# A change to a kernel

A Trainium2 kernel in Tile for eight cores. Each change is traced through the code before it is run; then its result is given, and at the end why.

## The inputs

From the reference program:

~~~python
kernel_name = 'mk_adj_ffn_d1_adj_r2_e188a3'
~~~

The reference program's inputs, by name, type and shape, before any split over the cores:

~~~text
x: bfloat16 [3327, 128]
adj: bfloat16 [3327, 3327]
L0_gnn_gat_W: bfloat16 [3, 128, 128]
L0_gnn_gat_a: bfloat16 [3, 256, 1]
L0_gnn_edge_Wih: bfloat16 [384, 128]
L0_gnn_edge_Whh: bfloat16 [384, 128]
L0_gnn_edge_bih: bfloat16 [384]
L0_gnn_edge_bhh: bfloat16 [384]
L0_gnn_node_Wih: bfloat16 [384, 128]
L0_gnn_node_Whh: bfloat16 [384, 128]
L0_gnn_node_bih: bfloat16 [384]
L0_gnn_node_bhh: bfloat16 [384]
L0_ffn_gamma: bfloat16 [128]
L0_ffn_beta: bfloat16 [128]
L0_ffn_Wr: bfloat16 [128, 8]
L0_ffn_br: bfloat16 [8]
L0_ffn_W1: bfloat16 [8, 128, 256]
L0_ffn_b1: bfloat16 [8, 256]
L0_ffn_W2: bfloat16 [8, 256, 128]
L0_ffn_b2: bfloat16 [8, 128]
~~~

## The kernel

This version passes the check below. Parts that the changes do not touch are left out, as marked.

~~~python
import concourse.bass as bass
from concourse import mybir
from concourse.masks import make_identity
from contextlib import ExitStack
F32 = mybir.dt.float32
BF = mybir.dt.bfloat16
FP = mybir.dt.float16
I32 = mybir.dt.int32
AF = mybir.ActivationFunctionType
ALU = mybir.AluOpType
AX = mybir.AxisListType
N = 3327
R = 416
DUP = 2912
T = 26
PR = 104
G4 = 4
D = 128
Q = 32
W = 80.0
S0 = 5.0
MAGIC = 12582912.0
EPS = 1e-5
def input_shard_spec():
    return {}
def general(tc, ins, out):
# ... lines 27 to 29 left out
    NT, C, NP = 26, 128, 3328
    with ExitStack() as ctx:
        sb = ctx.enter_context(tc.tile_pool(name="gsb", bufs=1))
        ps = ctx.enter_context(tc.tile_pool(name="gps", bufs=1, space=bass.MemoryType.PSUM))
        dr = ctx.enter_context(tc.tile_pool(name="gdr", bufs=1, space=bass.MemoryType.DRAM))
        def T_(shape, dt, name):
            return sb.tile(shape, dt, name="g_" + name)
        idf = T_([128, 128], F32, "idf")
        make_identity(nc, idf[:])
        idb = T_([128, 128], BF, "idb")
        nc.vector.tensor_copy(out=idb[:], in_=idf[:])
        NI = T_([128, 128], BF, "NI")
# ... lines 42 to 44 left out
        pA = ps.tile([128, 512], F32, name="g_pA")
        pB = ps.tile([128, 512], F32, name="g_pB")
        pC = ps.tile([128, 512], F32, name="g_pC")
        pD = ps.tile([128, 512], F32, name="g_pD")
# ... lines 49 to 62 left out
        def transpose(dst, src, rows=128):
            m = src.shape[1]
            nc.tensor.transpose(pA[0:m, 0:rows], src, idf[0:rows, 0:rows])
            nc.vector.tensor_copy(out=dst, in_=pA[0:m, 0:rows])
# ... lines 67 to 78 left out
        WT = T_([128, 3, 128], F32, "WT")
# ... lines 80 to 90 left out
        smT = T_([128, 36], F32, "smT")
# ... lines 92 to 137 left out
        E6 = dr.tile([6, NP], F32, name="g_E6")
        Ar = T_([128, NP], BF, "Ar")
        AT = T_([128, NT, 128], F32, "AT")
        PT = T_([128, NT, 128], F32, "PT")
        MT = T_([128, NT, 128], F32, "MT")
# ... lines 143 to 147 left out
        def load_rows(i):
            r0 = nc.s_assert_within(i * 128 - (i + 7) // 32, 0, N - 128)
            nc.gpsimd.dma_start(out=Ar[:, 0:N], in_=adj[bass.ds(r0, 128), :])
            w = Ar[:, bass.ds(r0, 128)]
            nc.vector.tensor_tensor(out=w, in0=w, in1=NI[:], op=ALU.mult)
            for t in range(NT):
                pt = (pA, pB)[t % 2][:].bitcast(BF)[:, 0:128]
                nc.tensor.transpose(pt, Ar[:, t * 128:(t + 1) * 128], idb[:])
                nc.vector.tensor_copy(out=AT[:, t, :], in_=pt)
            return r0
# ... lines 158 to 187 left out
        xnT = T_([128, 128], F32, "xnT")
# ... lines 189 to 198 left out
        def gru(k, sup, first):
# ... lines 200 to 217 left out
            if first:
                nc.vector.tensor_tensor(out=so[:], in0=gr[:, 2, :], in1=gr[:, 3, :], op=ALU.add)
            else:
                nc.vector.tensor_tensor(out=so[:], in0=so[:], in1=gr[:, 2, :], op=ALU.add)
                nc.vector.tensor_tensor(out=so[:], in0=so[:], in1=gr[:, 3, :], op=ALU.add)
        with tc.For_i(0, NT, 1) as i:
# ... lines 224 to 229 left out
            for t in range(NT):
                nc.tensor.matmul(pC[:, 0:128], lhsT=h[:, t, :], rhs=AT[:, t, :], start=(t == 0), stop=(t == NT - 1))
            nc.vector.tensor_copy(out=sT[0][:], in_=pC[:, 0:128])
            nc.vector.tensor_scalar(out=mp[:], in0=Ar[:], scalar1=0.0, scalar2=None, op0=ALU.is_gt)
            nc.vector.tensor_scalar(out=mm[:], in0=Ar[:], scalar1=0.0, scalar2=None, op0=ALU.is_lt)
            nc.vector.tensor_scalar(out=nb[:], in0=Ar[:], scalar1=0.0, scalar2=-9e15, op0=ALU.is_equal, op1=ALU.mult)
            for k in range(3):
                for s in range(2):
                    nc.gpsimd.dma_start(out=eb[:, s, :], in_=E6[3 * s + k:3 * s + k + 1, :].to_broadcast([128, NP]))
                nc.vector.tensor_tensor(out=att, in0=eb[:, 0, :], in1=mp[:], op=ALU.mult)
                nc.vector.tensor_tensor(out=tm, in0=eb[:, 1, :], in1=mm[:], op=ALU.mult)
# ... lines 241 to 243 left out
                nc.vector.tensor_scalar(out=att, in0=att, scalar1=mx[:], scalar2=None, op0=ALU.subtract)
                nc.scalar.activation(out=tm, in_=att, func=AF.Exp)
                nc.vector.tensor_reduce(out=sm1[:], in_=tm, axis=AX.X, op=ALU.add)
                nc.vector.reciprocal(out=sm1[:], in_=sm1[:])
# ... lines 248 to 269 left out
            nc.tensor.transpose(pA[:, 0:128], xn[:], idf[:])
            nc.vector.tensor_scalar(out=xnT[:], in0=pA[:, 0:128], scalar1=smT[:, 12:13], scalar2=smT[:, 13:14],
                                    op0=ALU.mult, op1=ALU.add)
            nc.vector.tensor_copy(out=xnb[:], in_=xnT[:])
            nc.tensor.matmul(pD[:, 256:264], lhsT=xnT[:], rhs=Wrf[:], start=True, stop=False)
            nc.tensor.matmul(pD[:, 256:264], lhsT=ones[:], rhs=br[:], start=False, stop=True)
            nc.vector.tensor_copy(out=lg[:], in_=pD[:, 256:264])
# ... lines 277 to 279 left out
            nc.vector.tensor_scalar(out=lg[:], in0=lg[:], scalar1=2.0, scalar2=ts[:], op0=ALU.mult, op1=ALU.subtract)
            nc.scalar.activation(out=wf[:], in_=lg[:], func=AF.Tanh, scale=0.5)
            nc.vector.tensor_scalar(out=wf[:], in0=wf[:], scalar1=0.5, scalar2=0.5, op0=ALU.mult, op1=ALU.add)
            nc.vector.tensor_tensor(out=wf[:], in0=wf[:], in1=mk[:], op=ALU.mult)
            for q in range(8):
                for c in range(2):
                    pt = (pA, pB)[c][:, 0:128]
                    nc.tensor.matmul(pt, lhsT=W1[:, q, c * 128:(c + 1) * 128], rhs=xnb[:], start=True, stop=True)
                    nc.scalar.activation(out=gl[:, c, :], in_=pt, func=AF.Gelu,
                                         bias=smT[:, 14 + 2 * q + c:15 + 2 * q + c])
                for c in range(2):
                    nc.tensor.matmul(pC[:, 0:128], lhsT=gl[:, c, :], rhs=W2[:, q, c, :], start=(c == 0), stop=False)
# ... lines 292 to 296 left out
def kernel(tc, ins, outs):
# ... lines 298 to 302 left out
    with ctx:
        dr = ctx.enter_context(tc.tile_pool(name="dr", bufs=1, space=bass.MemoryType.DRAM))
        sb = ctx.enter_context(tc.tile_pool(name="sb", bufs=1))
        wk = ctx.enter_context(tc.tile_pool(name="wk", bufs=2))
        def T_(shape, dt, name):
            return sb.tile(shape, dt, name=name)
        def row0(pid):
            return nc.s_assert_within(pid * R - (pid + 1) // 8, 0, N - R)
# ... lines 311 to 315 left out
        A = [T_([PR, 3328], BF, f"A{g}") for g in range(G4)]
# ... lines 317 to 323 left out
        nc.vector.memset(warm[:], 0.0)
        pid_s = nc.sync.partition_id()
        r0s = row0(pid_s)
        pid_v = nc.vector.partition_id()
# ... lines 328 to 330 left out
        for g in range(3):
            nc.vector.memset(A[g][:, DUP:DUP + 1], 0.0)
        nc.sync.dma_start(out=xo[:], in_=x[bass.ds(r0s, R), :].rearrange("(g p) d -> p g d", g=G4))
        def load_rows(g):
            nc.sync.dma_start(out=A[g][:, 0:DUP], in_=rows[:, g, 0:DUP])
            nc.sync.dma_start(out=A[g][:, DUP + 1:3328], in_=rows[:, g, DUP:3327])
        for g in range(3):
            load_rows(g)
        ones = T_([128, 1], BF, "ones")
        nc.gpsimd.memset(ones[:], 1.0)
        idb = T_([128, 128], BF, "idb")
        make_identity(nc, idb[:])
        idh = T_([128, 128], FP, "idh")
        nc.gpsimd.tensor_copy(out=idh[:], in_=idb[:])
        avg = T_([128, 128], F32, "avg")
        nc.gpsimd.memset(avg[:], 1.0 / 128)
        NI = T_([PR, PR], BF, "NI")
# ... lines 348 to 355 left out
        nc.gpsimd.iota(x7[:, 0, :, :], pattern=[[0, 3], [-1, Q]], base=int(S0), channel_multiplier=0,
                       allow_small_or_imprecise_dtypes=True)
        nc.gpsimd.affine_select(out=x7[:, 0, :, :], in_=x7[:, 0, :, :], compare_op=ALU.is_ge, fill=0.0, base=-6,
                                pattern=[[0, 3], [0, Q]], channel_multiplier=1)
        nc.gpsimd.affine_select(out=x7[:], in_=x7[:], compare_op=ALU.not_equal, fill=1.0, base=0,
                                pattern=[[-3, 2], [-1, 3], [0, Q]], channel_multiplier=1)
        x8 = T_([7, 99], BF, "x8")
        nc.gpsimd.tensor_copy(out=x8[:, 0:96], in_=x7[:, 0, :, :].rearrange("k h q -> k (h q)"))
        nc.gpsimd.tensor_copy(out=x8[:, 96:99], in_=x7[:, 1, :, 0])
        FT = T_([96, R], BF, "FT")
# ... lines 366 to 369 left out
        nc.vector.memset(dm1[:], 1.0)
        nc.scalar.activation(out=dmy[:, 0:1], in_=dm1[:], func=AF.Exp)
        AT = T_([128, T, R], BF, "AT")
        P = T_([128, T, R], BF, "P")
        h = T_([128, T, D], FP, "h")
        hown = T_([PR, G4, D], FP, "hown")
        hT = T_([128, R], FP, "hT")
        dn = T_([PR, G4], F32, "dn")
        pb = ctx.enter_context(tc.tile_pool(name="pb", bufs=1, space=bass.MemoryType.PSUM))
        B = [pb.tile([128, 512], F32, name=f"B{i}") for i in range(8)]
        turn = {"tp": 0, "mp": 0, "xe": 0}
        rings = {"tp": (0, 1, 2, 3), "mp": (5, 6), "xe": (7, 3, 5, 6, 4)}
        def bank(ring, dt):
            k = rings[ring][turn[ring] % len(rings[ring])]
            turn[ring] += 1
            return B[k][:] if dt == F32 else B[k][:].bitcast(dt)
        def tpt(dt=BF):
            return bank("tp", dt)
        def mpt():
            return bank("mp", F32)
        def xet(dt=F32):
            return bank("xe", dt)
        def fill(n, k, w=256):
            for _ in range(n):
                nc.tensor.matmul(B[k][:, 0:w], lhsT=warm[:, 0:128], rhs=warm[:, 0:w], start=True, stop=True)
        def ln_aggr(st, np_, nt, name):
            mv = sb.tile([np_, nt, 2], F32, name="mv_" + name)
            for g in range(nt):
                nc.vector.bn_aggr(out=mv[:, g, :], in_=st[:, g, :])
            return mv
        def rsqrt_steps(var, np_, nt, scale, eps, name):
            v = sb.tile([np_, nt], F32, name="v_" + name)
            ih = sb.tile([np_, nt], I32, name="ih_" + name)
            y = sb.tile([np_, nt], F32, name="y_" + name)
            a = sb.tile([np_, nt], F32, name="a_" + name)
            t = sb.tile([np_, nt], F32, name="t_" + name)
# ... lines 406 to 425 left out
        aT = T_([128, 6], BF, "aT")
        fill(8, 4)
        pt = tpt()
        for i in range(3):
            nc.tensor.transpose(pt[:, i * 128:(i + 1) * 128], Wg[:, i, :], idb[:])
        nc.tensor.transpose(pt[:, 384:390], sma[:], idb[0:6, 0:6])
        nc.scalar.copy(out=WgT[:], in_=pt[:, 0:384].rearrange("p (i m) -> p i m", i=3))
        nc.scalar.copy(out=aT[:], in_=pt[:, 384:390])
        fill(4, 4)
        vp = mpt()
        for i in range(3):
            nc.tensor.matmul(vp[:, i:i + 1], lhsT=WgT[:, i, :], rhs=aT[:, 2 * i:2 * i + 1], start=True, stop=True)
        vf = T_([128, 3], F32, "vf")
        nc.scalar.copy(out=vf[:], in_=vp[:, 0:3])
        pt = tpt()
        for g in range(G4):
            nc.tensor.transpose(pt[:, g * PR:(g + 1) * PR], xo[:, g, :], idb[0:PR, 0:PR])
        xoT = T_([128, G4, PR], BF, "xoT")
        nc.scalar.copy(out=xoT[:], in_=pt[:, 0:R].rearrange("p (g i) -> p g i", g=G4))
        vm = mpt()
        fill(2, 4)
        nc.tensor.matmul(vm[:, 0:3], lhsT=avg[:], rhs=vf[:], start=True, stop=True)
        fill(7, 4)
        BLK = ((0, 9), (9, 9), (18, 8))
        def win(g):
            w = A[g][:, bass.ds(pid_v * R + g * PR, PR)]
            nc.vector.tensor_tensor(out=w, in0=w, in1=NI[:], op=ALU.mult)
        ptv = {}
        def trans(g, b):
            t0, n = BLK[b]
            av = A[g][:].rearrange("r (j t) -> r t j", t=T)
            pv = tpt()[:, 0:n * PR].rearrange("p (k i) -> p k i", i=PR)
            for k in range(n):
                nc.tensor.transpose(pv[:, k, :], av[:, t0 + k, :], idb[0:PR, 0:PR])
            ptv[g, b] = pv
        def evac(g, b, eng):
            t0, n = BLK[b]
            dst = AT[:, t0:t0 + n, g * PR:(g + 1) * PR]
            if eng is nc.scalar:
                nc.scalar.copy(out=dst, in_=ptv.pop((g, b)))
            else:
                nc.vector.tensor_copy(out=dst, in_=ptv.pop((g, b)))
        def mask(g, b):
            t0, n = BLK[b]
            gs = slice(g * PR, (g + 1) * PR)
            nc.vector.tensor_scalar(out=P[:, t0:t0 + n, gs], in0=AT[:, t0:t0 + n, gs], scalar1=0.0, scalar2=None,
                                    op0=ALU.is_gt)
        sto = T_([PR, G4, 6], F32, "sto")
# ... lines 474 to 506 left out
        us = T_([PR, G4, 6], F32, "us")
        nc.scalar.copy(out=us[:], in_=up[0:PR, 0:24].rearrange("p (g k) -> p g k", k=6))
        evac(0, 0, nc.scalar)
        trans(0, 1)
        trans(0, 2)
        fill(2, 4)
        u = T_([PR, G4, 3], F32, "u")
        nc.vector.tensor_tensor(out=u[:], in0=us[:, :, 0:3], in1=us[:, :, 3:6], op=ALU.add)
        nc.vector.tensor_tensor(out=u[:], in0=u[:], in1=rstdo[:].unsqueeze(2).to_broadcast([PR, G4, 3]), op=ALU.mult)
        nc.vector.tensor_tensor(out=pk1[:, :, 9], in0=rstdo[:], in1=pk1[:, :, 8], op=ALU.subtract)
        nc.vector.tensor_copy(out=pk1[:, :, 0:3], in_=u[:])
# ... lines 518 to 534 left out
        def logits(g):
            gs = slice(g * PR, (g + 1) * PR)
            for t in range(T):
                c = t % 4
                nc.tensor.matmul(eps_[32 * c:32 * c + 32, gs], lhsT=u32[:, t, :], rhs=P[:, t, gs], start=(t < 4),
                                 stop=(t >= T - 4))
        def es_copy(lo, hi):
            nc.scalar.copy(out=es[:, lo:hi], in_=eps_[:, lo:hi])
        def logits2(g, e2):
            gs = slice(g * PR, (g + 1) * PR)
            nc.tensor.matmul(e2[0:PR, 3 * g:3 * g + 3], lhsT=es[:, gs], rhs=sel[:], start=True, stop=True)
        def mid1():
            evac(0, 2, nc.scalar)
        mid1()
        scr = dr.tile([16, T * 10], BF, name="scr")
        nc.sync.dma_start(out=scr[:].rearrange("a f -> (a f)").rearrange("(g p k) -> p g k", g=G4, k=10), in_=pk1[:])
        ua = T_([128, T, 10], BF, "ua")
        uf = ua[:].rearrange("p t k -> p (t k)")
# ... lines 553 to 568 left out
        mask(0, 2)
        fill(5, 4)
        evac(1, 2, nc.vector)
        nc.vector.memset(xsb[0:1, 0:1, 0:1], 0.0)
        nc.vector.memset(xsb[96:128, 25:26, 127:128], 0.0)
        nc.sync.dma_start(out=xsb[0:112], in_=x[0:2912, :].rearrange("(p t) d -> p t d", t=T))
        nc.sync.dma_start(out=xsb[112:128], in_=x[2911:3327, :].rearrange("(p t) d -> p t d", t=T))
        wraw = {}
        for nm in ("edge_Wih", "edge_Whh", "node_Wih", "node_Whh"):
            w = T_([128, 3, 128], BF, "raw_" + nm)
            nc.sync.dma_start(out=w[:], in_=ins[pre + nm].rearrange("(c n) k -> n c k", c=3))
            wraw[nm] = w
        for k, nm in enumerate(("edge_bih", "edge_bhh", "node_bih", "node_bhh")):
            nc.sync.dma_start(out=sm[3 * k:3 * k + 3, :], in_=ins[pre + nm].rearrange("(c n) -> c n", c=3))
        nc.sync.dma_start(out=sm[12:13, :], in_=ins["L0_ffn_gamma"].rearrange("(o d) -> o d", o=1))
        nc.sync.dma_start(out=sm[13:14, :], in_=ins["L0_ffn_beta"].rearrange("(o d) -> o d", o=1))
        nc.sync.dma_start(out=sm[14:30, :], in_=ins["L0_ffn_b1"].rearrange("e (c p) -> (e c) p", c=2))
        win(2)
        mask(1, 0)
# ... lines 588 to 592 left out
        mask(1, 1)
        fill(4, 4)
        evac(2, 2, nc.vector)
        win(3)
# ... lines 597 to 626 left out
        def norm(t, eng):
            if eng is nc.scalar:
                nc.scalar.activation(out=h[:, t, :], in_=xsb[:, t, :], func=AF.Identity, bias=nmr[:, t:t + 1],
                                     scale=rstd[:, t:t + 1])
            else:
                eng.tensor_scalar(out=h[:, t, :], in0=xsb[:, t, :], scalar1=mean[:, t:t + 1],
                                  scalar2=rstd[:, t:t + 1], op0=ALU.subtract, op1=ALU.mult)
# ... lines 634 to 636 left out
        def ah(lo, hi):
            for t in range(lo, hi):
                nc.tensor.matmul(nsp[:, 0:R], lhsT=h[:, t, :], rhs=AT[:, t, :], start=(t == 0), stop=(t == T - 1))
        ah(0, 4)
        e = T_([PR, G4, 3], F32, "e")
# ... lines 642 to 651 left out
        nc.vector.tensor_copy(out=pk[:, :, 0:3], in_=sM[:])
        nc.scalar.activation(out=pk[:, :, 3:6], in_=fr[:], func=AF.Exp)
        for t in range(14, 18):
            norm(t, nc.gpsimd)
# ... lines 656 to 663 left out
        nc.vector.memset(W1[0:1, 0:1, 0:1], 0.0)
        nc.sync.dma_start(out=W1[:], in_=ins["L0_ffn_W1"].rearrange("e d h -> d e h"))
        nc.sync.dma_start(out=W2[:], in_=ins["L0_ffn_W2"].rearrange("e (c p) d -> p e c d", c=2))
        nc.sync.dma_start(out=b2[:], in_=ins["L0_ffn_b2"][:, :])
        nc.sync.dma_start(out=Wr[:], in_=ins["L0_ffn_Wr"][:, :])
        nc.sync.dma_start(out=br[:], in_=ins["L0_ffn_br"].rearrange("(o e) -> o e", o=1))
        nc.sync.dma_start(out=xq[:], in_=x[bass.ds(r0s, R), :].rearrange("(p g) d -> p g d", g=G4))
        nc.sync.dma_start(out=dnb[:], in_=adj[:, :].flatten()[bass.ds(r0s * (N + 1), R, N + 1)].rearrange(
            "(p g) -> p g", g=G4))
        for t in range(18, T):
            norm(t, nc.gpsimd)
        smT = T_([128, 30], F32, "smT")
        wT = {}
        def wprep(nm):
            pt = tpt()
            for c in range(3):
                nc.tensor.transpose(pt[:, c * 128:(c + 1) * 128], wraw[nm][:, c, :], idb[:])
            w = T_([128, 3, 128], BF, "T_" + nm)
            nc.scalar.copy(out=w[:], in_=pt[:, 0:384].rearrange("p (c n) -> p c n", c=3))
            wT[nm] = w
        wprep("node_Wih")
        wprep("edge_Whh")
        wprep("node_Whh")
        wprep("edge_Wih")
        fill(4, 4)
        pt = tpt()
        nc.tensor.transpose(pt[:, 0:30], sm[:], idb[0:30, 0:30])
        nc.scalar.copy(out=smT[:], in_=pt[:, 0:30])
        bsum = T_([128, 2, 3], F32, "bsum")
        bh = T_([128, 2, 3], F32, "bh")
        bq = T_([128, 2], F32, "bq")
        nc.gpsimd.tensor_tensor(out=bsum[:, 0, :], in0=smT[:, 0:3], in1=smT[:, 3:6], op=ALU.add)
        nc.gpsimd.tensor_tensor(out=bsum[:, 1, :], in0=smT[:, 6:9], in1=smT[:, 9:12], op=ALU.add)
        nc.gpsimd.tensor_scalar(out=bh[:], in0=bsum[:], scalar1=0.5, scalar2=None, op0=ALU.mult)
        nc.gpsimd.tensor_scalar(out=bq[:, 0:1], in0=smT[:, 5:6], scalar1=0.5, scalar2=None, op0=ALU.mult)
        nc.gpsimd.tensor_scalar(out=bq[:, 1:2], in0=smT[:, 11:12], scalar1=0.5, scalar2=None, op0=ALU.mult)
        nc.gpsimd.tensor_copy(out=dn[:], in_=dnb[:])
        Wc = T_([128, 3, 384], FP, "Wc")
        hns = [T_([128, R], (F32, FP)[k], f"hn{k}") for k in range(2)]
        whalf = T_([128, 128], BF, "whalf")
        bnn = T_([128, 1], F32, "bnn")
        half = T_([128, 1], F32, "half")
        def wc_part(i):
            cp = tpt(F32)
            nc.tensor.matmul(cp[:, 0:384], lhsT=WgT[:, i, :], rhs=wT["node_Wih"][:].rearrange("m c n -> m (c n)"),
                             start=True, stop=True)
            nc.scalar.mul(out=Wc[:, i, :], in_=cp[:, 0:384], mul=1.0 / 3)
        def hn_part(k):
            ps = tpt(F32)
            nm = ("edge_Whh", "node_Whh")[k]
            nc.tensor.matmul(ps[:, 0:R], lhsT=wT[nm][:, 2, :], rhs=hT[:], start=True, stop=True)
            nc.scalar.activation(out=hns[k][:], in_=ps[:, 0:R], func=AF.Identity, bias=bq[:, k:k + 1], scale=0.5)
        def own_part():
            pt = tpt(FP)
            for g in range(G4):
                nc.tensor.transpose(pt[:, g * PR:(g + 1) * PR], hown[:, g, :], idh[0:PR, 0:PR])
            nc.scalar.copy(out=hT[:], in_=pt[:, 0:R])
        for g in range(G4):
            nc.scalar.activation(out=hown[:, g, :], in_=xo[:, g, :], func=AF.Identity, bias=nmo[:, g:g + 1],
                                 scale=rstdo[:, g:g + 1])
        Wrg = T_([128, 8], F32, "Wrg")
# ... lines 725 to 727 left out
        def router_const():
            nc.gpsimd.tensor_scalar(out=whalf[:], in0=wT["node_Whh"][:, 2, :], scalar1=0.5, scalar2=0.0, op0=ALU.mult,
                                    op1=ALU.add)
            nc.gpsimd.tensor_tensor(out=bnn[:], in0=smT[:, 8:9], in1=bq[:, 1:2], op=ALU.add)
            nc.gpsimd.memset(half[:], 0.5)
            nc.gpsimd.tensor_scalar(out=Wrg[:], in0=Wr[:], scalar1=smT[:, 12:13], scalar2=None, op0=ALU.mult)
            nc.gpsimd.tensor_copy(out=Wrh[:, 0:8], in_=Wrg[:])
            nc.gpsimd.tensor_tensor(out=Wrh[:, 8:16], in0=Wrg[:], in1=Wrh[:, 0:8], op=ALU.subtract)
            nc.gpsimd.tensor_copy(out=bt[:], in_=smT[:, 13:14])
            ps = tpt(F32)
            nc.tensor.matmul(ps[0:PR, 0:8], lhsT=bt[:].to_broadcast([128, PR]), rhs=Wr[:], start=True, stop=False)
            nc.tensor.matmul(ps[0:PR, 0:8], lhsT=ones1[:, 0:PR], rhs=br[:], start=False, stop=True)
            nc.scalar.copy(out=cbc[:], in_=ps[0:PR, 0:8])
        Gt = T_([128, T, 96], BF, "Gt")
        sp = [B[4], B[3]]
        rings["tp"] = (0, 1, 2)
        GB = ((0, 5), (5, 5), (10, 4), (14, 4), (18, 4), (22, 4))
        xps = {}
        def expand(b):
            t0, n = GB[b]
            xp = mpt()
            xpv = xp[:, 0:99 * n].rearrange("p (k c) -> p k c", c=99)
            for k in range(n):
                nc.tensor.matmul(xpv[:, k, :], lhsT=ev[:, t0 + k, :], rhs=x8[:], start=True, stop=True)
            gs_ = wk.tile([128, 5, 3], F32, name="gs_")
            nc.vector.tensor_copy(out=gs_[:, 0:n, :], in_=xpv[:, :, 96:99])
            nc.vector.scalar_tensor_tensor(
                out=Gt[:, t0:t0 + n, :].rearrange("p k (h q) -> p k h q", q=Q),
                in0=xpv[:, :, 0:96].rearrange("p k (h q) -> p k h q", q=Q), scalar=0.0,
                in1=gs_[:, 0:n, :].unsqueeze(3).to_broadcast([128, n, 3, Q]), op0=ALU.is_equal, op1=ALU.mult)
        def S_mm(gg, t0, n):
            for t in range(t0, t0 + n):
                for g in gg:
                    nc.tensor.matmul(sp[g // 2][0:PR, g % 2 * 96:(g % 2 + 1) * 96], lhsT=P[:, t, g * PR:(g + 1) * PR],
                                     rhs=Gt[:, t, :], start=(t == 0 and g == gg[0]), stop=(t == T - 1),
                                     skip_group_check=True)
# ... lines 764 to 785 left out
        GT = T_([96, T, 128], BF, "GT")
        i1b = iot1[0:PR].unsqueeze(1).to_broadcast([PR, 6, Q])
        def softmax_half(b):
            S = sp[b][0:PR, 0:192].rearrange("p (a q) -> p a q", q=Q)
            tq = wk.tile([PR, 6, Q], F32, name="tq")
            nc.vector.scalar_tensor_tensor(out=tq[:], in0=S, scalar=0.0, in1=i1b, op0=ALU.is_gt, op1=ALU.mult)
            qs = wk.tile([PR, 6], F32, name="qs")
            nc.vector.tensor_reduce(out=qs[:], in_=tq[:], axis=AX.X, op=ALU.max)
            nc.vector.tensor_tensor(out=tq[:], in0=tq[:], in1=qs[:].unsqueeze(2).to_broadcast([PR, 6, Q]),
                                    op=ALU.subtract)
            ee = wk.tile([PR, 6, Q], F32, name="ee")
            nc.scalar.activation(out=ee[:], in_=tq[:], func=AF.Exp, scale=W)
            nc.vector.tensor_tensor(out=tq[:], in0=ee[:], in1=S, op=ALU.mult)
            den = wk.tile([PR, 6], F32, name="den")
# ... lines 800 to 802 left out
            Fr = wk.tile([PR, 6, Q], BF, name="Fr")
            nc.vector.tensor_tensor(out=Fr[:], in0=ee[:], in1=den[:].unsqueeze(2).to_broadcast([PR, 6, Q]),
                                    op=ALU.mult)
            return Fr
        def softmax_out(b, Fr):
            pt = tpt()
            for g in range(2):
                nc.tensor.transpose(pt[0:96, g * PR:(g + 1) * PR],
                                    Fr[:, 3 * g:3 * g + 3, :].rearrange("p h q -> p (h q)"), idb[0:PR, 0:PR])
            dst = FT[:, 2 * PR * b:2 * PR * (b + 1)]
            (nc.vector.tensor_copy if b else nc.scalar.copy)(out=dst, in_=pt[0:96, 0:2 * PR])
        def gt_part(t0, eng):
            n = min(8, T - t0)
            pt = tpt()
            for k in range(n):
                nc.tensor.transpose(pt[0:96, k * 128:(k + 1) * 128], Gt[:, t0 + k, :], idb[:])
            (nc.scalar.copy if eng is nc.scalar else nc.vector.tensor_copy)(
                out=GT[:, t0:t0 + n, :], in_=pt[0:96, 0:n * 128].rearrange("q (k j) -> q k j", j=128))
        Fr0 = softmax_half(0)
# ... lines 822 to 835 left out
        ah(18, 22)
        nsT = T_([128, R], FP, "nsT")
        sw = T_([PR, G4 * 3], F32, "sw")
        wv = T_([PR, G4 * 3], BF, "wv")
# ... lines 840 to 846 left out
        def gate(ps, c, wh, xs, with_h):
            mm = [(wh[:, c, :], hT)] if with_h else []
            mm += [(wx(c), xx) for wx, xx in xs]
            for j, (l, r) in enumerate(mm):
                nc.tensor.matmul(ps[:, 0:R], lhsT=l, rhs=r[:], start=(j == 0), stop=(j == len(mm) - 1))
        xs_e = [(lambda c: wT["edge_Wih"][:, c, :], nsT)]
        er = T_([128, R], FP, "er")
        ez = T_([128, R], FP, "ez")
        en = T_([128, R], F32, "en")
        en2 = T_([128, R], F32, "en2")
        enb = T_([128, R], FP, "enb")
        def edge_part(k):
            if k == 0:
                nc.scalar.copy(out=nsT[:], in_=nsp[:, 0:R])
            elif k == 1:
                ps = B[0]
                gate(ps, 0, wT["edge_Whh"], xs_e, True)
                nc.scalar.activation(out=er[:], in_=ps[:, 0:R], func=AF.Tanh, bias=bh[:, 0, 0:1], scale=0.5)
                nc.gpsimd.tensor_scalar(out=er[:], in0=er[:], scalar1=1.0, scalar2=1.0, op0=ALU.mult, op1=ALU.add)
                nc.gpsimd.tensor_tensor(out=en2[:], in0=er[:], in1=hns[0][:], op=ALU.mult)
            elif k == 2:
                ps = B[1]
                gate(ps, 2, wT["edge_Whh"], xs_e, False)
                nc.scalar.activation(out=en[:], in_=ps[:, 0:R], func=AF.Identity, bias=smT[:, 2:3])
                nc.gpsimd.tensor_tensor(out=en[:], in0=en[:], in1=en2[:], op=ALU.add)
            elif k == 3:
                ps = B[2]
                gate(ps, 1, wT["edge_Whh"], xs_e, True)
                nc.scalar.activation(out=ez[:], in_=ps[:, 0:R], func=AF.Tanh, bias=bh[:, 0, 1:2], scale=0.5)
                nc.gpsimd.tensor_scalar(out=ez[:], in0=ez[:], scalar1=0.5, scalar2=0.5, op0=ALU.mult, op1=ALU.add)
        def negatives(lo, hi):
            for k in range(lo, hi, 2):
                nc.gpsimd.tensor_scalar(out=P[:, k:k + 2, PR:R], in0=AT[:, k:k + 2, PR:R], scalar1=0.0, scalar2=None,
                                        op0=ALU.min)
        def bad_sum(lo, hi):
            for t in range(lo, hi):
                if t < T:
                    nc.tensor.matmul(B[0][0:1, 0:R - PR], lhsT=ones[:], rhs=P[:, t, PR:R], start=(t == 0),
                                     stop=False, skip_group_check=True)
                else:
                    t -= T
                    nc.tensor.matmul(B[0][0:1, 0:256], lhsT=ones[0:PR], rhs=A[0][:, t * 256:(t + 1) * 256],
                                     start=False, stop=False, skip_group_check=True)
        eap = ctx.enter_context(tc.tile_pool(name="eap", bufs=10))
        acc = B[0:3]
        negs = iter(range(0, T, 2))
        def negative(n=1):
            for _ in range(n):
                k = next(negs, None)
                if k is not None:
                    negatives(k, k + 2)
# ... lines 898 to 900 left out
        def e_trio(t):
            Es = []
            for i in range(3):
                E = xet()
# ... lines 905 to 907 left out
            for i in (1, 0, 2):
                EA = eap.tile([128, R], FP, name="EA")
                if i == 1 and t % 4 != 3:
                    nc.vector.tensor_tensor(out=EA[:], in0=Es[i][:, 0:R], in1=AT[:, t, :], op=ALU.mult)
                else:
                    Eb = eap.tile([128, R], BF, name="Eb")
                    nc.scalar.copy(out=Eb[:], in_=Es[i][:, 0:R])
                    nc.vector.tensor_tensor(out=EA[:], in0=Eb[:], in1=AT[:, t, :], op=ALU.mult)
                EAs[t, i] = EA
        LA = 2
        ed = T_([128, R], FP, "ed")
        eo = T_([128, R], FP, "eo")
        for t in range(T + LA):
            if t < T:
# ... lines 922 to 930 left out
            if t >= LA:
                for i in range(3):
                    nc.tensor.matmul(acc[i][:, 0:R], lhsT=h[:, t - LA, :], rhs=EAs.pop((t - LA, i))[:],
                                     start=(t == LA), stop=(t == T + LA - 1))
            if t == 13:
                nc.scalar.activation(out=enb[:], in_=en[:], func=AF.Tanh)
            if t == 15:
                nc.gpsimd.tensor_tensor(out=ed[:], in0=hT[:], in1=enb[:], op=ALU.subtract)
# ... lines 939 to 941 left out
                negative()
        negative(13)
        oT = [T_([128, R], FP, f"oT{i}") for i in range(3)]
        nc.scalar.copy(out=oT[0][:], in_=acc[0][:, 0:R])
        nc.vector.tensor_copy(out=oT[1][:], in_=acc[1][:, 0:R])
        nc.scalar.copy(out=oT[2][:], in_=acc[2][:, 0:R])
        xs_n = [(lambda c, i=i: Wc[:, i, c * 128:(c + 1) * 128], oT[i]) for i in range(3)]
        nr = T_([128, R], FP, "nr")
        nz = T_([128, R], FP, "nz")
        nn = T_([128, R], F32, "nn")
        nb = T_([128, R], FP, "nb")
        nd = T_([128, R], FP, "nd")
        so = T_([128, R], FP, "so")
        zc = T_([128, R], FP, "zc")
        zh = T_([128, R], FP, "zh")
        pr, pz, pn = xet(), xet(), xet()
        parts = ((pr, 0, wT["node_Whh"][:, 0, :]), (pz, 1, wT["node_Whh"][:, 1, :]), (pn, 2, whalf[:]))
        for ps, c, w in parts:
            nc.tensor.matmul(ps[:, 0:R], lhsT=w, rhs=hT[:], start=True, stop=False)
            for i in range(3):
                nc.tensor.matmul(ps[:, 0:R], lhsT=Wc[:, i, c * 128:(c + 1) * 128], rhs=oT[i][:], start=False,
                                 stop=(i == 2))
        nc.scalar.activation(out=nr[:], in_=pr[:, 0:R], func=AF.Tanh, bias=bh[:, 1, 0:1], scale=0.5)
        nc.scalar.activation(out=nz[:], in_=pz[:, 0:R], func=AF.Tanh, bias=bh[:, 1, 1:2], scale=0.5)
        nc.vector.tensor_tensor(out=nd[:], in0=nr[:], in1=hns[1][:], op=ALU.mult)
        nc.vector.tensor_scalar(out=zh[:], in0=nz[:], scalar1=0.5, scalar2=0.5, op0=ALU.mult, op1=ALU.add)
        nc.vector.tensor_tensor(out=nn[:], in0=pn[:, 0:R], in1=nd[:], op=ALU.add)
        nc.scalar.activation(out=zc[:], in_=nz[:], func=AF.Identity, scale=-0.5, bias=half[:])
        nc.scalar.activation(out=nb[:], in_=nn[:], func=AF.Tanh, bias=bnn[:])
        nc.scalar.activation(out=dmy[:, 1:2], in_=nb[0:1, 0:1], func=AF.Gelu)
        nc.vector.tensor_tensor(out=zh[:], in0=zh[:], in1=hT[:], op=ALU.mult)
        nc.vector.tensor_tensor(out=zh[:], in0=zh[:], in1=eo[:], op=ALU.add)
        nc.vector.tensor_tensor(out=so[:], in0=nb[:], in1=zc[:], op=ALU.mult)
        nc.vector.tensor_tensor(out=so[:], in0=so[:], in1=zh[:], op=ALU.add)
        bad_sum(0, 12)
        pt = xet(FP)
        sov = so[:].rearrange("d (p g) -> d g p", g=G4)
        for g in range(G4):
            nc.tensor.transpose(pt[0:PR, g * 128:(g + 1) * 128], sov[:, g, :], idh[:])
        bad_sum(12, 13 + T)
        nc.tensor.matmul(B[0][0:1, 0:12], lhsT=ones[0:PR], rhs=wv[:], start=False, stop=True, skip_group_check=True)
        bad = T_([1, 8], F32, "bad")
        bada = T_([1, 8, 8], F32, "bada")
        badj = T_([1, R - PR], F32, "badj")
        nc.vector.memset(bad[:], 0.0)
        fill(3, 1, 512)
        x2 = T_([PR, G4, D], F32, "x2")
        st2 = T_([PR, G4, 6], F32, "st2")
        for g in range(G4):
            nc.vector.scalar_tensor_tensor(out=x2[:, g, :], in0=pt[0:PR, g * 128:(g + 1) * 128],
                                           scalar=dn[:, g:g + 1], in1=xq[:, g, :], op0=ALU.mult, op1=ALU.add)
        for g in range(G4):
            nc.vector.bn_stats(out=st2[:, g, :], in_=x2[:, g, :])
        mv2 = ln_aggr(st2, PR, G4, "2")
        for rs2 in rsqrt_steps(mv2[:, :, 1], PR, G4, 1.0 + EPS, EPS * EPS, "2"):
            pass
        xnh = T_([PR, G4, D], FP, "xnh")
        nmr2 = T_([PR, G4], F32, "nmr2")
        nc.vector.scalar_tensor_tensor(out=nmr2[:], in0=mv2[:, :, 0], scalar=-1.0, in1=rs2[:], op0=ALU.mult,
                                       op1=ALU.mult)
        pt = xet(FP)
        for g in range(G4):
            if g % 2 == 0:
                nc.vector.tensor_scalar(out=xnh[:, g, :], in0=x2[:, g, :], scalar1=mv2[:, g, 0:1],
                                        scalar2=rs2[:, g:g + 1], op0=ALU.subtract, op1=ALU.mult)
            else:
                nc.scalar.activation(out=xnh[:, g, :], in_=x2[:, g, :], func=AF.Identity, bias=nmr2[:, g:g + 1],
                                     scale=rs2[:, g:g + 1])
            nc.tensor.transpose(pt[:, g * PR:(g + 1) * PR], xnh[:, g, :], idh[0:PR, 0:PR])
            fill(1, 1)
        xnT = T_([128, R], BF, "xnT")
        xhT = T_([128, R], FP, "xhT")
        nc.vector.tensor_scalar(out=xnT[:, 0:2 * PR], in0=pt[:, 0:2 * PR], scalar1=smT[:, 12:13],
                                scalar2=smT[:, 13:14], op0=ALU.mult, op1=ALU.add)
        nc.scalar.activation(out=xnT[:, 2 * PR:R], in_=pt[:, 2 * PR:R], func=AF.Identity, bias=smT[:, 13:14],
                             scale=smT[:, 12:13])
        nc.scalar.activation(out=badj[:], in_=B[0][0:1, 0:R - PR], func=AF.Copy, accum_out=bad[:, 0:1])
        with tc.collective(replica_groups=[list(range(8))], shared_outs=[bada[:]], sems=1) as cc:
            (recv,) = cc.sems
            inc = cc.remote_dma_broadcast_einops(bada[:], bad[:], remote_sem=recv, repeat="R p f -> S p R f")
            cc.wait_inc(recv, inc, acquire=[bada[:]])
        nc.vector.tensor_copy(out=xhT[:], in_=pt[:, 0:R])
        g1s = {}
        def up_proj(j):
            e_, c = divmod(j, 2)
            ps = xet()
            nc.tensor.matmul(ps[:, 0:R], lhsT=W1[:, e_, c * 128:(c + 1) * 128], rhs=xnT[:], start=True, stop=True)
            g1 = P[:, j, :]
            nc.scalar.activation(out=g1, in_=ps[:, 0:R], func=AF.Gelu, bias=smT[:, 14 + j:15 + j])
            g1s[j] = g1
        rings["xe"] = (7, 5, 6, 4)
        turn["xe"] = 0
        for j in range(4):
            up_proj(j)
        lp = acc[1]
        for g in range(G4):
            nc.tensor.matmul(lp[0:PR, 16 * g:16 * g + 16], lhsT=xhT[:, g * PR:(g + 1) * PR], rhs=Wrh[:], start=True,
                             stop=True)
        lg = T_([PR, G4, 8], F32, "lg")
        lpv = lp[0:PR, 0:64].rearrange("p (g k) -> p g k", k=16)
        nc.vector.tensor_tensor(out=lg[:], in0=lpv[:, :, 0:8], in1=cbc[:].unsqueeze(1).to_broadcast([PR, G4, 8]),
                                op=ALU.add)
        nc.vector.tensor_tensor(out=lg[:], in0=lpv[:, :, 8:16], in1=lg[:], op=ALU.add)
        top = T_([PR, G4, 8], F32, "top")
        for g in range(G4):
            nc.vector.max(out=top[:, g, :], in_=lg[:, g, :])
        tsum = T_([PR, G4], F32, "tsum")
        nc.vector.tensor_tensor(out=tsum[:], in0=top[:, :, 0], in1=top[:, :, 1], op=ALU.add)
        msk = T_([PR, G4, 8], F32, "msk")
        nc.vector.tensor_tensor(out=msk[:], in0=lg[:], in1=top[:, :, 1:2].to_broadcast([PR, G4, 8]), op=ALU.is_ge)
        dl = T_([PR, G4, 8], F32, "dl")
        nc.vector.scalar_tensor_tensor(out=dl[:], in0=lg[:], scalar=2.0,
                                       in1=tsum[:].unsqueeze(2).to_broadcast([PR, G4, 8]), op0=ALU.mult,
                                       op1=ALU.subtract)
        nc.scalar.activation(out=dl[:], in_=dl[:], func=AF.Tanh, scale=0.5)
        nc.vector.tensor_scalar(out=dl[:], in0=dl[:], scalar1=0.5, scalar2=0.5, op0=ALU.mult, op1=ALU.add)
        wf = T_([PR, G4, 8], F32, "wf")
        wfb = T_([PR, G4, 8], BF, "wfb")
        nc.vector.tensor_tensor(out=wfb[:], in0=dl[:], in1=msk[:], op=ALU.mult)
        nc.vector.tensor_tensor(out=wf[:], in0=dl[:], in1=msk[:], op=ALU.mult)
        y = [acc[2][0:PR, (g % 2) * D:(g % 2 + 1) * D] if g < 2 else B[3][0:PR, (g % 2) * D:(g % 2 + 1) * D]
             for g in range(G4)]
        yv = [bk[0:PR, 0:2 * D].rearrange("p (g d) -> p g d", g=2) for bk in (acc[2], B[3])]
        ye = {0: acc[0], 1: acc[1]}
        def down(j):
            e_, c = divmod(j, 2)
            for g in range(G4):
                nc.tensor.matmul(ye[e_][0:PR, g * D:(g + 1) * D], lhsT=g1s[j][:, g * PR:(g + 1) * PR],
                                 rhs=W2[:, e_, c, :], start=(c == 0 and g == 0), stop=(c == 1 and g == G4 - 1),
                                 skip_group_check=True)
        def add(e_, gg):
            for g in gg:
                nc.vector.scalar_tensor_tensor(out=x2[:, g, :], in0=ye[e_][0:PR, g * D:(g + 1) * D],
                                               scalar=wf[:, g, e_:e_ + 1], in1=x2[:, g, :], op0=ALU.mult, op1=ALU.add)
        wpss = {}
        def spread(k, bk):
            wpss[k] = bk[:].bitcast(BF)
            for c in range(2):
                for g in range(G4):
                    o = c * R + g * PR
                    nc.tensor.transpose(wpss[k][:, o:o + PR],
                                        wfb[:, g, 2 * k + c:2 * k + c + 1].to_broadcast([PR, 128]), idb[0:PR, 0:PR])
        def spread_out(k):
            nc.vector.tensor_copy(out=AT[:, 16 + 2 * k:18 + 2 * k, :],
                                  in_=wpss[k][:, 0:2 * R].rearrange("p (c i) -> p c i", c=2))
        def weigh(j):
            eng = nc.gpsimd if j < 8 else nc.vector
            eng.tensor_tensor(out=AT[:, j, :], in0=g1s[j], in1=AT[:, 16 + j // 2, :], op=ALU.mult)
        def down_w(j):
            for g in range(G4):
                nc.tensor.matmul(y[g], lhsT=AT[:, j, g * PR:(g + 1) * PR], rhs=W2[:, j // 2, j % 2, :],
                                 start=False, stop=(j == 15), skip_group_check=True)
        up_proj(4)
        down(0)
        up_proj(5)
        down(1)
        up_proj(6)
        down(2)
        up_proj(7)
        down(3)
        up_proj(8)
        wT8 = T_([8, R], BF, "wT8")
        spread(1, B[3])
        pt = acc[2][:].bitcast(BF)
        for g in range(G4):
            nc.tensor.transpose(pt[0:8, g * PR:(g + 1) * PR], wfb[:, g, :], idb[0:PR, 0:PR])
        add(0, (0, 1))
        spread_out(1)
        for j in range(4, 8):
            weigh(j)
        add(0, (2, 3))
        nc.scalar.copy(out=wT8[:], in_=pt[0:8, 0:R])
        up_proj(9)
        up_proj(10)
        spread(2, B[3])
        add(1, (0, 1))
        spread_out(2)
        up_proj(11)
        up_proj(12)
        for g in range(G4):
            nc.tensor.matmul(y[g], lhsT=wT8[:, g * PR:(g + 1) * PR], rhs=b2[:], start=(g % 2 == 0),
                             stop=False, skip_group_check=True)
        spread(3, acc[0])
        weigh(8)
        weigh(9)
        spread_out(3)
        add(1, (2, 3))
        down_w(4)
        up_proj(13)
        down_w(8)
        up_proj(14)
        down_w(5)
        down_w(9)
        weigh(10)
        weigh(11)
        weigh(12)
        up_proj(15)
        down_w(6)
        down_w(10)
        down_w(11)
        weigh(13)
        weigh(14)
        weigh(15)
        down_w(7)
        for j in range(12, 16):
            down_w(j)
        res = [T_([PR, 2, D], BF, f"res{b}") for b in range(2)]
        for b in range(2):
            nc.vector.tensor_tensor(out=res[b][:], in0=yv[b], in1=x2[:, 2 * b:2 * b + 2, :],
                                    op=ALU.add)
        fm = T_([1, 1], F32, "fm")
        fi = T_([1, 1], I32, "fi")
        nc.vector.tensor_reduce(out=fm[:], in_=bada[:], axis=AX.XY, op=ALU.add)
        nc.vector.tensor_scalar(out=fi[:], in0=fm[:], scalar1=0.0, scalar2=None, op0=ALU.is_lt)
        order.close()
        every = [T_([PR, 8, 2 * D], BF, f"every{b}") for b in range(2)]
        with tc.collective(replica_groups=[list(range(8))], shared_outs=[every[0][:], every[1][:]], sems=2) as cc:
            incs = [cc.remote_dma_broadcast_einops(every[b][:], res[b][:].rearrange("p g d -> p (g d)"),
                                                   remote_sem=cc.sems[b], repeat="R p f -> S p R f")
                    for b in range(2)]
            for b in range(2):
                cc.wait_inc(cc.sems[b], incs[b], acquire=[every[b][:]])
        for b in range(2):
            o = out[0:7 * R, :].rearrange("(r p g) d -> p r g d", p=PR, g=G4)
            nc.sync.dma_start(out=o[:, :, 2 * b:2 * b + 2, :],
                              in_=every[b][:, 0:7, :].rearrange("p r (g d) -> p r g d", g=2))
            o = out[2915:3327, :].rearrange("(p g) d -> p g d", g=G4)
            nc.scalar.dma_start(out=o[:, 2 * b:2 * b + 2, :],
                                in_=every[b][1:PR, 7, :].rearrange("p (g d) -> p g d", g=2))
        nc.scalar.dma_start(out=out[2912:2913, :], in_=every[0][0:1, 7, D:2 * D])
        nc.scalar.dma_start(out=out[2913:2915, :].rearrange("(o g) d -> o (g d)", o=1), in_=every[1][0:1, 7, :])
        flag = nc.values_load(fi[0:1, 0:1], min_val=0, max_val=1 << 20)
    with tc.If(flag > 0, preferred_fallthrough_block=False):
        general(tc, ins, out)
~~~

## The check

Each version is built for the chip and then run in the instruction-level simulator with its race detector on. The run must end, and the outputs must be finite and agree with the reference within bounds. A version can fail by a data race, a semaphore race, a deadlock, NaN or inf, wrong values, a read of memory that it has not written, or a refusal by the build. The simulator fills memory that was never written with NaN and refuses most reads of bytes that still belong to an earlier tile. Tile gives a tile its slot at its first write; tiles of one tag take their slots in the order in which the code first writes them, while other ready work may be reordered; a deadlock over slots is found when the kernel is built. The race detector takes semaphore waits and drains, with what follows from them, as order. Queue order serves between TensorE's matmuls and transposes, except in the row-tile case below; on another engine it does not order a compute instruction's write after an earlier compute instruction's read, whatever the distance. It also counts as data races, when nothing orders them, two engines on one PSUM bank and 32-partition quadrant, reads included; two matmuls from different row tiles of one tiling mode into one bank and quadrant; and two Pool instructions in which different Q7 cores both read or both write the same 16 partitions, the cores being counted from each operand's start partition. A wait on an engine's compute instruction covers its earlier compute instructions. Most reads of SBUF or PSUM bytes last written under another tensor's name are refused, padding included.

## Change 1, to the kernel above

~~~diff
--- before.py
+++ after.py
@@ -984,7 +984,7 @@
         bada = T_([1, 8, 8], F32, "bada")
         badj = T_([1, R - PR], F32, "badj")
         nc.vector.memset(bad[:], 0.0)
-        fill(3, 1, 512)
+        fill(1, 1)
         x2 = T_([PR, G4, D], F32, "x2")
         st2 = T_([PR, G4, 6], F32, "st2")
         for g in range(G4):
@@ -999,7 +999,7 @@
         nmr2 = T_([PR, G4], F32, "nmr2")
         nc.vector.scalar_tensor_tensor(out=nmr2[:], in0=mv2[:, :, 0], scalar=-1.0, in1=rs2[:], op0=ALU.mult,
                                        op1=ALU.mult)
-        pt = xet(FP)
+        pts = [xet(FP), xet(FP)]
         for g in range(G4):
             if g % 2 == 0:
                 nc.vector.tensor_scalar(out=xnh[:, g, :], in0=x2[:, g, :], scalar1=mv2[:, g, 0:1],
@@ -1007,20 +1007,22 @@
             else:
                 nc.scalar.activation(out=xnh[:, g, :], in_=x2[:, g, :], func=AF.Identity, bias=nmr2[:, g:g + 1],
                                      scale=rs2[:, g:g + 1])
-            nc.tensor.transpose(pt[:, g * PR:(g + 1) * PR], xnh[:, g, :], idh[0:PR, 0:PR])
+        for g in range(G4):
+            nc.tensor.transpose(pts[g // 2][:, g % 2 * PR:(g % 2 + 1) * PR], xnh[:, g, :], idh[0:PR, 0:PR])
             fill(1, 1)
         xnT = T_([128, R], BF, "xnT")
         xhT = T_([128, R], FP, "xhT")
-        nc.vector.tensor_scalar(out=xnT[:, 0:2 * PR], in0=pt[:, 0:2 * PR], scalar1=smT[:, 12:13],
+        nc.vector.tensor_scalar(out=xnT[:, 0:2 * PR], in0=pts[0][:, 0:2 * PR], scalar1=smT[:, 12:13],
                                 scalar2=smT[:, 13:14], op0=ALU.mult, op1=ALU.add)
-        nc.scalar.activation(out=xnT[:, 2 * PR:R], in_=pt[:, 2 * PR:R], func=AF.Identity, bias=smT[:, 13:14],
+        nc.scalar.activation(out=xnT[:, 2 * PR:R], in_=pts[1][:, 0:2 * PR], func=AF.Identity, bias=smT[:, 13:14],
                              scale=smT[:, 12:13])
+        for b in range(2):
+            nc.vector.tensor_copy(out=xhT[:, b * 2 * PR:(b + 1) * 2 * PR], in_=pts[b][:, 0:2 * PR])
         nc.scalar.activation(out=badj[:], in_=B[0][0:1, 0:R - PR], func=AF.Copy, accum_out=bad[:, 0:1])
         with tc.collective(replica_groups=[list(range(8))], shared_outs=[bada[:]], sems=1) as cc:
             (recv,) = cc.sems
             inc = cc.remote_dma_broadcast_einops(bada[:], bad[:], remote_sem=recv, repeat="R p f -> S p R f")
             cc.wait_inc(recv, inc, acquire=[bada[:]])
-        nc.vector.tensor_copy(out=xhT[:], in_=pt[:, 0:R])
         g1s = {}
         def up_proj(j):
             e_, c = divmod(j, 2)
@@ -1059,9 +1061,9 @@
         wfb = T_([PR, G4, 8], BF, "wfb")
         nc.vector.tensor_tensor(out=wfb[:], in0=dl[:], in1=msk[:], op=ALU.mult)
         nc.vector.tensor_tensor(out=wf[:], in0=dl[:], in1=msk[:], op=ALU.mult)
-        y = [acc[2][0:PR, (g % 2) * D:(g % 2 + 1) * D] if g < 2 else B[3][0:PR, (g % 2) * D:(g % 2 + 1) * D]
+        y = [acc[2][0:PR, (g % 2) * D:(g % 2 + 1) * D] if g < 2 else acc[0][0:PR, (g % 2) * D:(g % 2 + 1) * D]
              for g in range(G4)]
-        yv = [bk[0:PR, 0:2 * D].rearrange("p (g d) -> p g d", g=2) for bk in (acc[2], B[3])]
+        yv = [bk[0:PR, 0:2 * D].rearrange("p (g d) -> p g d", g=2) for bk in (acc[2], acc[0])]
         ye = {0: acc[0], 1: acc[1]}
         def down(j):
             e_, c = divmod(j, 2)
@@ -1101,16 +1103,18 @@
         down(3)
         up_proj(8)
         wT8 = T_([8, R], BF, "wT8")
+        pt = acc[2][:].bitcast(BF)
+        for g in range(G4):
+            nc.tensor.transpose(pt[0:8, g * PR:(g + 1) * PR], wfb[:, g, :], idb[0:PR, 0:PR])
         spread(1, B[3])
-        pt = acc[2][:].bitcast(BF)
-        for g in range(G4):
-            nc.tensor.transpose(pt[0:8, g * PR:(g + 1) * PR], wfb[:, g, :], idb[0:PR, 0:PR])
-        add(0, (0, 1))
+        nc.vector.tensor_copy(out=wT8[:], in_=pt[0:8, 0:R])
+        for e_ in (6, 7):
+            nc.sync.dma_start(out=AT[:, 16 + e_, :], in_=wT8[e_:e_ + 1, :].unsqueeze(1).to_broadcast([1, 128, R]))
+        add(0, (0,))
         spread_out(1)
         for j in range(4, 8):
             weigh(j)
-        add(0, (2, 3))
-        nc.scalar.copy(out=wT8[:], in_=pt[0:8, 0:R])
+        add(0, (1, 2, 3))
         up_proj(9)
         up_proj(10)
         spread(2, B[3])
@@ -1121,10 +1125,8 @@
         for g in range(G4):
             nc.tensor.matmul(y[g], lhsT=wT8[:, g * PR:(g + 1) * PR], rhs=b2[:], start=(g % 2 == 0),
                              stop=False, skip_group_check=True)
-        spread(3, acc[0])
         weigh(8)
         weigh(9)
-        spread_out(3)
         add(1, (2, 3))
         down_w(4)
         up_proj(13)
@@ -1142,9 +1144,11 @@
         weigh(13)
         weigh(14)
         weigh(15)
+        down_w(12)
+        down_w(13)
         down_w(7)
-        for j in range(12, 16):
-            down_w(j)
+        down_w(14)
+        down_w(15)
         res = [T_([PR, 2, D], BF, f"res{b}") for b in range(2)]
         for b in range(2):
             nc.vector.tensor_tensor(out=res[b][:], in0=yv[b], in1=x2[:, 2 * b:2 * b + 2, :],
~~~

### Trace

1. The hunks, in order.
 - `fill(3, 1, 512)` becomes `fill(1, 1)`: fewer dummy matmuls into B[1].
 - `pt = xet(FP)` becomes `pts`, two turns of the "xe" ring. The transposes move into their own loop, two blocks per bank.
 - `xnT` and `xhT` read `pts`. The `xhT` copy is split in two and moves above the `badj` activation.
 - `y[2]`, `y[3]` and the second half of `yv` move from B[3] to acc[0], that is B[0].
 - The `wfb` transposes precede `spread(1, B[3])`. The `wT8` copy moves to VectorE, and two DMAs write `AT[:, 22, :]` and `AT[:, 23, :]`.
 - `add(0, ...)` is split as (0,) and (1,2,3).
 - `spread(3, acc[0])` and `spread_out(3)` go.
 - `down_w(12)` and `down_w(13)` come before `down_w(7)`.

2. Does the reduced fill feed a result? `fill` writes `B[k][:, 0:w]` from `warm`, with start and stop. B[1] is acc[1], copied to `oT[1]` earlier, and the next meaningful write there is `lp`, whose matmuls have `start=True`. No later line reads fill data, so this is timing only.

3. Which banks are `pts`? The ring starts as (7,3,5,6,4); from t == 1 on it is (3,4,5,6,7), with `turn["xe"]` = 0 again. The printed `xet` call in the trio runs 3 × 26 = 78 turns if the omitted part of e_trio has none. Then pr, pz, pn take indices 72, 73, 74, which are banks 5, 6, 7. The transposed `so` takes index 75, bank 3, and `pts` take 76 and 77, banks 4 and 5. Any two consecutive turns give distinct banks in any case. Bank 5 held `pr`, read by the `nr` activation long before; Tile tracks that read against the new transposes. Afterwards `turn["xe"] = 0` with (7,5,6,4) makes the extra turn harmless: up_proj(0..3) use 7, 5, 6, 4. up_proj(1) overwrites B[5] and up_proj(3) B[4], both after the `pts` readers in program order and on the same tile handles.

4. Are the `pts` slices right? g=0 writes pts[0] columns 0:104, g=1 104:208, g=2 pts[1] 0:104, g=3 pts[1] 104:208. `xnT[:, 208:416]` reads `pts[1][:, 0:208]`, and `xhT` with b=1 fills 208:416 from the same place. All 416 columns are written. Each fp16 run has 104 elements starting at byte 0 or 208, even in length and 4-byte aligned, as the Trainium skill's PSUM page requires for paired transpose writes. All four `xnh` blocks are written by the preceding loop.

5. Could VectorE and ScalarE meet in pts[1]? ScalarE reads it for `xnT` and VectorE reads it for `xhT` with b=1. The pair touches one bank and would be a collision if unordered. Both go through the same B[5] tile, and Tile serializes two engines on one bank of a tensor, reads included. Closed.

6. Is B[0] free when it becomes the `y[2]`, `y[3]` accumulator? Its users in order are the bad_sum matmuls, `badj` reading row 0, `down(0)` and `down(1)` as `ye[0]` over columns 0:512, `add(0, (0,))`, `add(0, (1, 2, 3))`, and then the b2 matmuls. The b2 line for g=2 has `start=True` on acc[0][0:104, 0:128] and clears bits over the bank and four quadrants. By then both adds stand earlier in the code; they read cols 0:128 and 128:512, so Tile makes the matmul wait for them. `add(0, ...)` goes into `x2` and needs nothing later from the bank. The old code's `spread(3, acc[0])` after this point would have destroyed `y[2]`, but it is removed.

7. Do flags hold for the new group? For g=2 the start clears every column's bit; g=3 with start False writes 128:256 over clear bits and so overwrites. `down_w` for j in 4..15 then adds, each j once: 4, 8, 5, 9, 6, 10, 11, 12, 13, 7, 14, 15. That is all twelve, ending with j=15, where stop is set. Experts 0 and 1 (j 0..3) go through `add`, expert 1 from acc[1]. `yv[1]` reads acc[0][0:104, 0:256], both blocks of which are written. B[3] now serves spread(1) and spread(2) only, with spread_out(1) read before spread(2).

8. Is the bank of acc[2] sound? The `wfb` transposes write acc[2] as bf16 rows 0:8, VectorE copies them to `wT8`, and the b2 matmul for g=0 starts there afterwards. acc[2] was read into `oT[2]` earlier. The reader moved from ScalarE to VectorE, and both can read PSUM. Closed.

9. Do the DMAs give weigh(12..15) the right weights? `weigh(j)` reads `AT[:, 16 + j // 2, :]`: j=12 and 13 read slot 22, j=14 and 15 slot 23. The loop with e_=6 writes slot 22 from `wT8[6:7, :]`, and e_=7 writes slot 23. The old spread(3) wrote columns for wfb experts 6 and 7 to 22:24, the same content. Column order matches: `wT8[:, g*104 + i]` is group g, row i, as in spread. Bf16 stays bf16, so values are unchanged and no cast occurs, which the Trainium skill would restrict to GpSimd.

10. Is the DMA operand legal? The source is one partition, a step-0 dimension of 128, then 416 contiguous elements: [1,128,416]. No later dimension steps partitions, and a repeated source is allowed by the skill's DMA page. The destination is [128,416], each element named once. Element counts agree at 53,248, and ranks differ by the leading 1. Whether the builder insists on identical ranks is not printed; nothing shown refuses it. One partition index 6 or 7 needs no quadrant start, since this is not a compute operand.

11. Can the DMA meet other users of AT slots 22, 23? Earlier readers are `ah`, the trio's multiplications and Pool's `negatives` reading `AT[:, k:k + 2, PR:R]`. All precede in the code on the AT tile, so Tile gives waits. `weigh(12)` on VectorE waits for the DMA's full count. `wT8` has no later writer; the b2 matmul only reads it. weigh(j) writes slots 4..15, disjoint from 22 and 23.

12. Do any removed blocks drop a needed write or wait? spread_out(1) fills 18:20 for weigh 4..7, and spread_out(2) fills 20:22 for weigh 8..11. `add(1, (2, 3))` still reads acc[1] before the results. `down_w(12)` follows all weigh lines. The DMA depends on `wT8`, which depends on `wfb`, with no path back: no cycle.

13. Nothing followed to a failure. The riskiest new accesses are the broadcast DMA with its rank difference and the reuse of B[0] for `y`; the second is closed by `add(0, (1, 2, 3))` standing before the b2 matmuls on the same tile. The forecast is a pass, with a build refusal of the DMA shapes as the chief residue.

Verdict before the run: it passes the check (chance of passing: 78 in 100).

### Result

The version passed the check.

## Why change 1 passed

A near version produced NaN or inf:

~~~text
concourse.bass_interp.WorkerFailure: Worker process crashed during simulation: 1 (exit code 1), 2 (exit code 1), 3 (exit code 1), 4 (exit code 1), 5 (exit code 1), 6 (exit code 1), 7 (exit code 1), 8 (exit code 1)
Worker 1 raised bass_rust.NonfiniteError: B3_202 has 4 nan elements, 0.007512019230769231%
(The other workers' errors are in this exception's `raised`, and on stderr.)
~~~

From that version to this one:

~~~diff
--- before.py
+++ after.py
@@ -1024,5 +1024,4 @@
             inc = cc.remote_dma_broadcast_einops(bada[:], bad[:], remote_sem=recv, repeat="R p f -> S p R f")
             cc.wait_inc(recv, inc, acquire=[bada[:]])
-        nc.vector.tensor_copy(out=xhT[:], in_=pt[:, 0:R])
         g1s = {}
         def up_proj(j):
~~~

The change gives the second transposes a new name, `pts`, so `pt` keeps its earlier meaning: the transposes of `so`, which `x2` consumes. The easiest break was an `xhT` copy that still read `pt`. The copy from `pts[b][:, 0:2 * PR]`, b = 0 and 1, fills all 416 columns, and the old `nc.vector.tensor_copy(out=xhT[:], in_=pt[:, 0:R])` is gone.

The near version kept that line, after the new copies, so it would overwrite `xhT` before the `lp` matmuls. Its `pt` is `xet` turn 75, bank 3, which the message's `B3_202` fits. The `so` transposes write only `pt[0:PR, ...]`, 104 partitions; the copy reads 128. Rows 104 to 127 hold older data, likely fp32 bits of the trio read as fp16, some of which are NaN patterns. The message gives 4 elements and 0.0075%, that is 4 of 53,248 = 128 × 416, the shape of this copy. It names the tensor, not the instruction, but that copy is the only line in which the two versions differ, and without it the run passes. The rule comes from the code: a Python name reads its last assignment.

The other moves also hold: `add(0, (0,))` and `add(0, (1, 2, 3))` have read expert 0's sums from B[0] before the b2 matmul with `start` clears the bank's written-bits and overwrites there.

On a chip. No chip run of this version is shown, and a pass in the simulator leaves that open.

The trace in hindsight. The pass rests on step 4, which traces `xnT` and `xhT` to `pts` and finds all 416 columns written; step 6 closes the B[0] reuse. No step asked what `pt` still named or that the old copy's removal mattered.

Step 11 is false in "Earlier readers are `ah`, the trio's multiplications and Pool's `negatives`": `mask(0, 2)` also reads AT slots 18 to 25, 22 and 23 among them, and it too stands earlier on the AT tile. Step 6's list of B[0] users likewise leaves out the `wv` matmul that closes the bad_sum group; it stands before `badj`, so the conclusion holds.

Step 3's turn count rests on left-out lines; the near version's `B3_202` fits its bank 3 for the `so` transposes. The result settles step 10's doubt: the build took the DMA from `[1, 128, R]` to `[128, R]`.

To carry over. When a change renames a reused variable for a second PSUM view, check every later read of the old name: it now gets the earlier bank, whose written partitions may be fewer than the read covers.
